# A change to a kernel

A Trainium2 kernel in raw Bass. Each change is traced through the code before it is run; then its result is given, and at the end why.

## The kernel

This version passes the check below.

~~~python
from contextlib import ExitStack
import concourse.bass as bass
from concourse import mybir
P = 128
ALU = mybir.AluOpType
ACT = mybir.ActivationFunctionType
F32 = mybir.dt.float32
F16 = mybir.dt.float16
BF16 = mybir.dt.bfloat16
I32 = mybir.dt.int32
AX_X = mybir.AxisListType.X
BIG = 3.0e38
LN_EPS = 1e-5
def gnn_two_layer_kernel(nc, x, src, src_cols, dst, edge_attr, eps, theta_t, theta_b, phi_t, phi_b, out):
    N, D = x.shape
    E = src.shape[0]
    COLS = -(-E // P)
    LAST = E - (P - 1) * COLS
    T = 31
    CHUNKS = COLS // T
    PAIRS = CHUNKS // 2
    A = -(-N // P)
    NT = N - (A - 1) * P
    FULL = (LAST // T) // 2
    assert COLS == CHUNKS * T and CHUNKS == 2 * PAIRS and FULL == PAIRS - 1 and 0 < LAST < COLS
    PB = 8
    TBL = 4
    Q = ((12, 12), (12, 12))
    G = tuple(tuple(T - q for q in pair) for pair in Q)
    QMAX = max(q for pair in Q for q in pair)
    SPLITS = 3
    H = -(-A // 2)
    BANK = 4
    BANKS = 3
    def odd_rows(q):
        return q // (q & -q)
    assert all(odd_rows(q) > 1 for pair in Q for q in pair) and QMAX <= BANK * BANKS and H * P <= 2048
    GROUPS = [(0, 5), (5, 9), (9, H)]
    NG = len(GROUPS)
    CENTRE = N // 2
    assert N - CENTRE <= 2048
    HALF = COLS // 2
    A2 = 2 * H
    assert A <= CHUNKS <= A2
    FIRST = [(0, H - H % 2), (H - H % 2, A)]
    WHOLE = A // PB * PB
    NODES = [(a, a + PB) for a in range(0, WHOLE - PB, PB)]
    NODES += [(a, min(a + TBL, A)) for a in range(WHOLE - PB, A, TBL)]
    table_d = [nc.dram_tensor(f"table{L}_d", (A * P, D), F32) for L in range(2)]
    key_d = nc.dram_tensor("key_d", (COLS * P,), F16)
    scan_d = [nc.dram_tensor(f"scan{L}_d", (P * COLS, D), F32) for L in range(2)]
    with ExitStack() as ctx:
        def sb(name, shape, dt=F32):
            return ctx.enter_context(nc.sbuf_tensor(name, shape, dt))
        def psum(name, shape):
            return ctx.enter_context(nc.psum_tensor(name, shape, F32))
        def sem(name):
            return ctx.enter_context(nc.semaphore(name))
        dst_i = sb("dst_i", [P, COLS], I32)
        src_i = sb("src_i", [P, COLS], I32)
        same = sb("same", [P, COLS])
        dst_c = sb("dst_c", [P, COLS], F16)
        mask = sb("mask", [P, COLS, 2], BF16)
        idx = [sb(f"idx{s}", [P, T], I32) for s in range(2)]
        gat = [sb(f"gat{s}", [P, G[0][s], D]) for s in range(2)]
        attr = [sb(f"attr{s}", [P, T, D]) for s in range(2)]
        msg = sb("msg", [P, D, T + 1])
        keep = sb("keep", [P, D, T + 1])
        state = [sb(f"state{s}", [P, D, T + 1]) for s in range(2)]
        rows = [sb(f"rows{s}", [P, T, D]) for s in range(2)]
        keyraw = [sb(f"keyraw{s}", [P, QMAX * P], F16) for s in range(2)]
        keyb = [sb(f"keyb{s}", [P, QMAX * (P + 2)], F16) for s in range(2)]
        onehot = sb("onehot", [P, H, QMAX * P], BF16)
        parts = sb("parts", [P, H, SPLITS, 2 * D], BF16)
        picked = sb("picked", [P, QMAX, 2, D])
        xin = sb("xin", [P, A, D])
        cen = sb("cen", [P, 2 * H, D])
        hid = sb("hid", [P, 2 * H, D])
        val = sb("val", [P, A, D])
        atab = sb("atab", [P, 2 * H, D])
        nstat = sb("nstat", [P, 4, A])
        hT = [sb(f"hT{g}", [65, PB * P]) for g in range(2)]
        wcat = sb("wcat", [65, 2 * D])
        eps_t = sb("eps_t", [P, 1])
        rowsel = sb("rowsel", [P, A2 * P], F16)
        fixsel = sb("fixsel", [P, A2 * P])
        iota_f = sb("iota_f", [P, P])
        pidx = sb("pidx", [P, 1])
        ident = sb("ident", [P, P])
        shift = sb("shift", [P, P])
        wrap = sb("wrap", [P, P])
        pidx_h = sb("pidx_h", [P, 1], F16)
        negj = sb("negj", [P, 1])
        node = sb("node", [P, A2])
        signs = sb("signs", [P, 2, A2])
        signed = sb("signed", [P, HALF], BF16)
        rowno = sb("rowno", [P, A2])
        last = sb("last", [P, 1])
        cum = sb("cum", [P, A])
        scratch = sb("scratch", [P, A])
        has = sb("has", [P, A])
        end_i = sb("end_i", [P, A], I32)
        edge_i = sb("edge_i", [P, 4], I32)
        edge = sb("edge", [P, 4])
        flag = sb("flag", [P, 8])
        through = [sb(f"through{L}", [P, D]) for L in range(2)]
        throughT = [sb(f"throughT{L}", [D, P]) for L in range(2)]
        trail = sb("trail", [P, D])
        trailT = sb("trailT", [D, P])
        carryT = sb("carryT", [D, P + 1])
        carry = sb("carry", [P, D + 1])
        fixpen = sb("fixpen", [P, A])
        banks = psum("banks", [P, 8, 512])
        ps_gat = [banks[:, BANKS * s:BANKS * (s + 1), :] for s in range(2)]
        ps_row, ps_small = banks[:, 6, :], banks[:, 7, :]
        ps_fix, ps_hT, ps_tab = banks[:, 0:4, :], banks[:, 4:6, :], banks[:, 6:8, :]
        edges_in = sem("edges_in")
        x_in = [sem(f"x_in{g}") for g in range(2)]
        cols_in = sem("cols_in")
        key_out = sem("key_out")
        key_in = [[sem(f"key_in{L}{s}") for s in range(2)] for L in range(2)]
        small_in = sem("small_in")
        w_in = sem("w_in")
        attr_in = [sem(f"attr_in{s}") for s in range(2)]
        table_out = [sem(f"table_out{L}") for L in range(2)]
        gathered = [[sem(f"gathered{L}{s}") for s in range(2)] for L in range(2)]
        stored = [[sem(f"stored{L}{s}") for s in range(2)] for L in range(2)]
        ends_in = [[sem(f"ends_in{L}{g}") for g in range(len(NODES))] for L in range(2)]
        out_done = sem("out_done")
        pads_set = sem("pads_set")
        iota_done = sem("iota_done")
        numbers_done = sem("numbers_done")
        flags_ready = sem("flags_ready")
        keep_set = sem("keep_set")
        consts_ready = sem("consts_ready")
        var_ready = sem("var_ready")
        std_ready = sem("std_ready")
        table_ready = [sem(f"table_ready{L}") for L in range(2)]
        idx_ready = [sem(f"idx_ready{L}") for L in range(2)]
        summed = [sem(f"summed{L}") for L in range(2)]
        keys_made = sem("keys_made")
        key_ready = [sem(f"key_ready{L}") for L in range(2)]
        onehot_ready = [sem(f"onehot_ready{L}") for L in range(2)]
        groups_done = [sem(f"groups_done{L}") for L in range(2)]
        psum_read = [sem(f"psum_read{L}") for L in range(2)]
        half_summed = sem("half_summed")
        part_cast = [[sem(f"part{n}_cast{L}") for n in range(SPLITS)] for L in range(2)]
        rest_ready = [sem(f"rest_ready{L}") for L in range(2)]
        rowsel_ready = sem("rowsel_ready")
        row_mm = sem("row_mm")
        row_read = sem("row_read")
        cum_ready = sem("cum_ready")
        msg_ready = [sem(f"msg_ready{L}") for L in range(2)]
        carried = [sem(f"carried{L}") for L in range(2)]
        scanned = [sem(f"scanned{L}") for L in range(2)]
        unpacked = [sem(f"unpacked{L}") for L in range(2)]
        cum_mm = sem("cum_mm")
        end_ready = sem("end_ready")
        trail_ready = sem("trail_ready")
        trail_mm = sem("trail_mm")
        carryT_ready = sem("carryT_ready")
        carry_mm = sem("carry_mm")
        carry_ready = sem("carry_ready")
        fix_mm = sem("fix_mm")
        hid_ready = sem("hid_ready")
        hT_mm = sem("hT_mm")
        hT_copied = sem("hT_copied")
        tab_mm = sem("tab_mm")
        tab_copied = sem("tab_copied")
        out_ready = sem("out_ready")
        chunk_begun = sem("chunk_begun")
        dve_step = sem("dve_step")
        blocks_ready = sem("blocks_ready")
        masks_ready = sem("masks_ready")
        block = ctx.enter_context(nc.Block())
        dst_rows = dst[0:(P - 1) * COLS].rearrange("(p t) -> p t", p=P - 1)
        attr_head = edge_attr[0:(P - 1) * COLS, :].rearrange("(p t) f -> p (t f)", p=P - 1)
        attr_full = bass.AP(edge_attr.tensor, 0, [[COLS * D, P], [1, LAST * D]])
        def full_cols(v):
            return bass.AP(v.tensor, 0, [[COLS, P], [1, LAST]])
        def scan_rows(L):
            return scan_d[L].ap().rearrange("(p t) f -> p (t f)", p=P)
        def node_rows(v):
            return v[0:(A - 1) * P, :].rearrange("(a b) f -> b a f", b=P)
        def key_view(L, s):
            rows_ = odd_rows(Q[L][s])
            w = Q[L][s] * P // rows_
            return keyb[s][:, 0:rows_ * (w + 2)].rearrange("p (r c) -> p r c", c=w + 2)[:, :, 0:w]
        def pair_view(tile, a, b):
            return tile[:, a:b + b % 2, :].rearrange("p (h z) f -> p h (z f)", z=2)
        block_i = msg[:].rearrange("p f t -> p (f t)").bitcast(I32)[:, 0:COLS]
        @block.sync
        def _(sp):
            sp.dma_start(rows[0][:].rearrange("p t f -> p (t f)").bitcast(I32)[:, 0:COLS],
                         src_cols.rearrange("c p -> (c p)").rearrange("(q c) -> q c", q=P)).then_inc(cols_in, 16)
            cut = FIRST[0][1]
            sp.dma_start(xin[:, 0:cut, :], node_rows(x)[:, 0:cut, :]).then_inc(x_in[0], 16)
            sp.dma_start(xin[:, cut:A - 1, :], node_rows(x)[:, cut:A - 1, :]).then_inc(x_in[1], 16)
            sp.wait_ge(pads_set, 1)
            sp.dma_start(xin[0:NT, A - 1, :], x[(A - 1) * P:N, :]).then_inc(x_in[1], 16)
            for tile, v in ((src_i, src), (dst_i, dst)):
                head = v[0:(P - 1) * COLS].rearrange("(p t) -> p t", p=P - 1)
                sp.dma_start(tile[:, 0:LAST], full_cols(v)).then_inc(edges_in, 16)
                sp.dma_start(tile[0:P - 1, LAST:COLS], head[:, LAST:COLS]).then_inc(edges_in, 16)
                if tile is src_i:
                    sp.wait_ge(keys_made, 1)
                    sp.dma_start(key_d.ap().rearrange("(q c) -> q c", q=P),
                                 rows[1][:].rearrange("p t f -> p (t f)").bitcast(F16)[:, 0:COLS]).then_inc(key_out, 16)
            def load_key(L, k, s):
                n = Q[L][s] * P
                sp.dma_start(keyraw[s][:, 0:n], key_d.ap()[bass.ds((k * T + G[L][s]) * P, n)].unsqueeze(0).to_broadcast([P, n])
                             ).then_inc(key_in[L][s], 16)
            sp.wait_ge(key_out, 16)
            for s in range(2):
                load_key(0, s, s)
            for s in range(2):
                sp.dma_start(attr[s][:].rearrange("p t f -> p (t f)"),
                             attr_full[:, s * T * D:(s + 1) * T * D]).then_inc(attr_in[s], 16)
            sp.dma_start(eps_t[:], eps.rearrange("(a b) -> a b", a=1).to_broadcast([P, 1])).then_inc(small_in, 16)
            last_first = dst[(P - 1) * COLS:(P - 1) * COLS + 1].rearrange("(a b) -> a b", a=1)
            with nc.allow_non_contiguous_dma(reason="one dst of each row"):
                sp.dma_start(edge_i[0:P - 1, 0:1], dst_rows[:, 0:1]).then_inc(small_in, 16)
                sp.dma_start(edge_i[P - 1:P, 0:1], last_first).then_inc(small_in, 16)
                sp.dma_start(edge_i[1:P, 1:2], dst_rows[:, COLS - 1:COLS]).then_inc(small_in, 16)
                sp.dma_start(edge_i[0:P - 1, 2:3], dst_rows[:, COLS - 1:COLS]).then_inc(small_in, 16)
                sp.dma_start(edge_i[0:P - 2, 3:4], dst_rows[1:P - 1, 0:1]).then_inc(small_in, 16)
                sp.dma_start(edge_i[P - 2:P - 1, 3:4], last_first).then_inc(small_in, 16)
            sp.dma_start(wcat[0:D, 0:D], phi_t).then_inc(w_in, 16)
            sp.dma_start(wcat[0:D, D:2 * D], theta_t).then_inc(w_in, 16)
            sp.dma_start(wcat[64:65, 0:D], phi_b.rearrange("(a b) -> a b", a=1)).then_inc(w_in, 16)
            sp.dma_start(wcat[64:65, D:2 * D], theta_b.rearrange("(a b) -> a b", a=1)).then_inc(w_in, 16)
            def store_chunk(L, i, s):
                sp.wait_ge(unpacked[L], 2 * i + s + 1)
                sp.dma_start(scan_rows(L)[:, bass.ds((2 * i + s) * T * D, T * D)],
                             rows[s][:].rearrange("p t f -> p (t f)")).then_inc(stored[L][s], 16)
            def store_table(L, tile, a, b, n):
                sp.wait_ge(table_ready[L], n)
                sp.dma_start(table_d[L].ap().rearrange("(a b) f -> b a f", b=P)[:, a:b, :], tile[:, a:b, :]).then_inc(table_out[L], 16)
            def next_key(L, i, s):
                sp.wait_ge(key_ready[L], 2 * i + s + 1)
                load_key(L, 2 * i + s + 2, s)
            for g, (a, b) in enumerate(FIRST):
                store_table(0, hid, a, b, g + 1)
            with sp.Fori(0, FULL - 1) as i:
                for s in range(2):
                    next_key(0, i, s)
                    sp.wait_ge(msg_ready[0], 2 * i + s + 1)
                    sp.dma_start(attr[s][:].rearrange("p t f -> p (t f)"),
                                 attr_full[:, bass.ds((2 * (i + 1) + s) * T * D, T * D)]).then_inc(attr_in[s], 16)
                    store_chunk(0, i, s)
            for s in range(2):
                c = 2 * FULL + s
                left = min(max(LAST - c * T, 0), T)
                next_key(0, FULL - 1, s)
                sp.wait_ge(msg_ready[0], c - 1)
                flat = attr[s][:].rearrange("p t f -> p (t f)")
                if left:
                    sp.dma_start(flat[:, 0:left * D], attr_full[:, c * T * D:(c * T + left) * D]).then_inc(attr_in[s], 16)
                sp.dma_start(flat[0:P - 1, left * D:T * D],
                             attr_head[:, (c * T + left) * D:(c + 1) * T * D]).then_inc(attr_in[s], 16)
                store_chunk(0, FULL - 1, s)
            for s in range(2):
                sp.wait_ge(key_ready[0], 2 * FULL + s + 1)
                load_key(1, s, s)
                store_chunk(0, FULL, s)
            for g, (a, b) in enumerate(NODES):
                store_table(1, cen, a, b, g + 1)
            with sp.Fori(0, PAIRS - 1) as i:
                for s in range(2):
                    next_key(1, i, s)
                    store_chunk(1, i, s)
            for s in range(2):
                store_chunk(1, PAIRS - 1, s)
            for g, (a, b) in enumerate(NODES):
                sp.wait_ge(out_ready, g + 1)
                if a < A - 1:
                    e = min(b, A - 1)
                    sp.dma_start(node_rows(out)[:, a:e, :], val[:, a:e, :]).then_inc(out_done, 16)
                if b == A:
                    sp.dma_start(out[(A - 1) * P:N, :], val[0:NT, A - 1, :]).then_inc(out_done, 16)
            sp.wait_ge(out_done, 16 * (sum(a < A - 1 for a, _ in NODES) + 1))
        @block.gpsimd
        def _(pool):
            nc.gpsimd.iota(pidx[:], [[0, 1]], base=0, channel_multiplier=1, allow_small_or_imprecise_dtypes=True)
            nc.gpsimd.iota(iota_f[:], [[1, P]], base=0, channel_multiplier=0, allow_small_or_imprecise_dtypes=True)
            nc.gpsimd.iota(node[:], [[P, A2]], base=0, channel_multiplier=1, allow_small_or_imprecise_dtypes=True
                           ).then_inc(iota_done, 1)
            nc.gpsimd.iota(fixsel[:], [[1, A2 * P]], base=0, channel_multiplier=0, allow_small_or_imprecise_dtypes=True
                           ).then_inc(numbers_done, 1)
            pool.wait_ge(blocks_ready, 1)
            nc.gpsimd.tensor_copy(mask[:, :, 1], block_i)
            nc.gpsimd.tensor_scalar(mask[:, :, 0], block_i, -1.0, 1.0, ALU.mult, ALU.add).then_inc(masks_ready, 1)
            def gather_chunk(L, i, s):
                pool.wait_ge(idx_ready[L], 2 * i + s + 1)
                pool.sem_inc(chunk_begun, 1)
                to = gat[s] if L == 0 else attr[s]
                for t in range(G[L][s]):
                    nc.gpsimd.indirect_dma_start(
                        out=to[:, t, :], out_offset=None, in_=table_d[L].ap(),
                        in_offset=bass.IndirectOffsetOnAxis(ap=idx[s][:, t:t + 1], axis=0),
                    ).then_inc(gathered[L][s], 16)
            for L in range(2):
                pool.wait_ge(table_out[L], 16 * len((FIRST, NODES)[L]))
                with pool.Fori(0, PAIRS) as i:
                    for s in range(2):
                        gather_chunk(L, i, s)
                for s in range(2):
                    pool.wait_ge(stored[L][s], 16 * PAIRS)
                pool.wait_ge(end_ready, 1)
                if L == 1:
                    pool.wait_ge(hid_ready, len(NODES))
                for g, (a0, a1) in enumerate(NODES):
                    for a in range(a0, a1):
                        nc.gpsimd.indirect_dma_start(
                            out=val[:, a, :], out_offset=None, in_=scan_d[L].ap(),
                            in_offset=bass.IndirectOffsetOnAxis(ap=end_i[:, a:a + 1], axis=0),
                        ).then_inc(ends_in[L][g], 16)
        @block.scalar
        def _(act):
            def load_idx(L, i, s):
                nc.scalar.copy(idx[s][:, 0:G[L][s]], src_i[:, bass.ds((2 * i + s) * T, G[L][s])]).then_inc(idx_ready[L], 1)
            def rebase_key(L, i, s):
                act.wait_ge(key_in[L][s], 16 * (i + 1))
                nc.scalar.activation(key_view(L, s), keyraw[s][:, 0:Q[L][s] * P].rearrange("p (r c) -> p r c", r=odd_rows(Q[L][s])),
                                     ACT.Identity, bias=negj[:]).then_inc(key_ready[L], 1)
            def root(n, a, b):
                act.wait_ge(var_ready, n)
                nc.scalar.activation(nstat[:, 3, a:b], nstat[:, 2, a:b], ACT.Sqrt).then_inc(std_ready, 1)
            def cast_part(L, g, n, tile, a, b):
                if n:
                    act.wait_ge(rest_ready[L], (SPLITS - 1) * g + n)
                nc.scalar.copy(parts[:, a // 2:-(-b // 2), n, :], pair_view(tile if n == 0 else atab, a, b)).then_inc(part_cast[L][n], 1)
            def count_row(k, half):
                act.wait_ge(row_mm, 2 * k + half + 1)
                if half == 0:
                    nc.scalar.copy(rowno[:, bass.ds(k, 1)], ps_row[:, HALF:HALF + 1])
                act.wait_ge(row_read, 2 * k + half + 1)
                nc.scalar.activation(signed[:], ps_row[:, 0:HALF], ACT.Sign, bias=node[:, bass.ds(k, 1)], scale=-1.0,
                                     accum_out=signs[:, half, bass.ds(k, 1)]).then_inc(row_read, 1)
            act.sem_inc(row_read, 1)
            act.wait_ge(edges_in, 64)
            for s in range(2):
                load_idx(0, 0, s)
            for g, (a, b) in enumerate(FIRST):
                root(g + 1, a, b)
            act.wait_ge(consts_ready, 1)
            rebase_key(0, 0, 0)
            act.wait_ge(table_ready[0], len(FIRST))
            for n in range(SPLITS):
                cast_part(0, 0, n, hid, 0, A)
            rebase_key(0, 0, 1)
            def rows_free(L, i):
                for s in range(2):
                    act.wait_ge(stored[L][s], 16 * (i + 1))
            def chunk(L, i, s, more):
                k = 2 * i + s
                nc.scalar.activation(keep[:, :, 1:T + 1], same[:, bass.ds(k * T, T)].unsqueeze(1).to_broadcast([P, D, T]), ACT.Copy,
                                     scale=(1.0, BIG)[L], bias=(0.0, -BIG)[L])
                if L == 0:
                    count_row(k, 0)
                act.wait_ge(summed[L], k + 1)
                if L == 1:
                    act.wait_ge(gathered[L][s], 16 * G[L][s] * (i + 1))
                if L == 0 and more:
                    load_idx(L, i + 1, s)
                nc.scalar.activation(msg[:, :, 1:T + 1].rearrange("p f t -> p t f"), attr[s][:],
                                     ACT.Relu if L == 0 else ACT.Copy).then_inc(msg_ready[L], 1)
                if L == 0:
                    count_row(k, 1)
                if more:
                    if L == 1:
                        act.wait_ge(msg_ready[L], k + 1)
                        load_idx(L, i + 1, s)
                    rebase_key(L, i + 1, s)
                act.wait_ge(scanned[L], k + 1)
                nc.scalar.copy(rows[s][:], state[s][:, :, 1:T + 1].rearrange("p f t -> p t f")).then_inc(unpacked[L], 1)
            def chunks(L):
                with act.Fori(0, PAIRS - 1) as i:
                    for s in range(2):
                        chunk(L, i, s, True)
                    rows_free(L, i)
                for s in range(2):
                    chunk(L, PAIRS - 1, s, False)
            act.wait_ge(flags_ready, 1)
            act.wait_ge(key_out, 16)
            chunks(0)
            for s in range(2):
                load_idx(1, 0, s)
                rebase_key(1, 0, s)
            def cast_rests(g):
                for n in range(1, SPLITS):
                    cast_part(1, g, n, cen, *NODES[g])
            root(3, *NODES[0])
            for g, (a, b) in enumerate(NODES):
                if g > 1:
                    cast_rests(g - 2)
                act.wait_ge(hT_mm, g + 1)
                nc.scalar.copy(hT[g % 2][0:D, 0:(b - a) * P].rearrange("f (k e) -> f k e", k=-(-(b - a) // TBL)),
                               ps_hT[0:D, 0:-(-(b - a) // TBL), 0:min(b - a, TBL) * P]).then_inc(hT_copied, 1)
                if g + 1 < len(NODES):
                    root(g + 4, *NODES[g + 1])
                act.wait_ge(tab_mm, g + 1)
                for z, tile in enumerate((cen, hid)):
                    n = min(b - a, TBL)
                    last_copy = nc.scalar.copy(
                        tile[:, a:b, :].rearrange("p (k a) f -> p k a f", a=n),
                        ps_tab[:, 0:(b - a) // n, 0:n * 2 * D].rearrange("p k (a c f) -> p k a c f", a=n, c=2)[:, :, :, z, :])
                last_copy.then_inc(table_ready[1], 1)
                act.wait_ge(table_ready[1], g + 1)
                cast_part(1, g, 0, cen, a, b)
            for g in range(len(NODES) - 2, len(NODES)):
                cast_rests(g)
            rows_free(0, PAIRS - 1)
            act.wait_ge(keep_set, 2)
            chunks(1)
        @block.vector
        def _(dve):
            steps = [0]
            def step(ins):
                steps[0] += 1
                ins.then_inc(dve_step, 1)
                dve.wait_ge(dve_step, steps[0])
            def over_features(v, n=A):
                return v.unsqueeze(2).to_broadcast([P, n, D])
            def layernorm_relu(n, a, b):
                x_, c, h = xin[:, a:b, :], cen[:, a:b, :], hid[:, a:b, :]
                total, mean, var, std = (nstat[:, j, a:b] for j in range(4))
                step(nc.vector.tensor_reduce(total, x_, AX_X, ALU.add))
                step(nc.vector.tensor_scalar(mean, total, 1.0 / D, None, ALU.mult))
                step(nc.vector.tensor_tensor(c, x_, over_features(mean, b - a), ALU.subtract))
                step(nc.vector.tensor_tensor(h, c, c, ALU.mult))
                step(nc.vector.tensor_reduce(total, h, AX_X, ALU.add))
                nc.vector.tensor_scalar(var, total, 1.0 / D, LN_EPS, ALU.mult, ALU.add).then_inc(var_ready, 1)
                dve.wait_ge(std_ready, n)
                step(nc.vector.reciprocal(mean, std))
                return nc.vector.scalar_tensor_tensor(h, c, 0.0, over_features(mean, b - a), ALU.max, ALU.mult)
            def take_rest(L, g, n, tile, a, b):
                dve.wait_ge(part_cast[L][n], g + 1)
                v = pair_view(tile if n == 0 else atab, a, b)
                nc.vector.tensor_tensor(pair_view(atab, a, b), v, parts[:, a // 2:-(-b // 2), n, :], ALU.subtract).then_inc(rest_ready[L], 1)
            nc.vector.memset(src_i[:, LAST:COLS], 0)
            nc.vector.memset(dst_i[:, LAST:COLS], N)
            nc.vector.memset(wcat[:], 0.0)
            nc.vector.memset(edge_i[:], -1)
            nc.vector.memset(xin[:, A - 1, :], 0.0).then_inc(pads_set, 1)
            nc.vector.memset(hid[:, A:A2, :], 0.0)
            dve.wait_ge(iota_done, 1)
            nc.vector.tensor_scalar(negj[:], pidx[:], -1.0, None, ALU.mult)
            nc.vector.tensor_copy(pidx_h[:], pidx[:])
            nc.vector.tensor_scalar(node[:], node[:], 0.5 - CENTRE, None, ALU.add).then_inc(consts_ready, 1)
            dve.wait_ge(cols_in, 16)
            cols_i = rows[0][:].rearrange("p t f -> p (t f)").bitcast(I32)[:, 0:COLS]
            low_i, high_i = (v[:].rearrange("p f t -> p (f t)").bitcast(I32)[:, 0:COLS] for v in state)
            keys = rows[1][:].rearrange("p t f -> p (t f)").bitcast(F16)[:, 0:COLS]
            nc.vector.tensor_scalar(low_i, cols_i, P - 1, None, ALU.bitwise_and)
            step(nc.vector.tensor_scalar(high_i, cols_i, 8, 7, ALU.logical_shift_right, ALU.logical_shift_left))
            nc.vector.tensor_tensor(keys, high_i, low_i, ALU.add).then_inc(keys_made, 1)
            for g, (a, b) in enumerate(FIRST):
                dve.wait_ge(x_in[g], 16 * (g + 1))
                layernorm_relu(g + 1, a, b).then_inc(table_ready[0], 1)
            dve.wait_ge(edges_in, 64)
            nc.vector.tensor_scalar(block_i, src_i[:], P, 7, ALU.bitwise_and, ALU.logical_shift_right).then_inc(blocks_ready, 1)
            def onehot_of(L, s, h):
                return nc.vector.tensor_scalar(onehot[:, h, 0:Q[L][s] * P], key_view(L, s), float(h * P), None, ALU.is_equal)
            def onehots(L, k, s):
                dve.wait_ge(key_ready[L], k + 1)
                for j, (a, b) in enumerate(GROUPS):
                    dve.wait_ge(groups_done[L], NG * k + j + 1)
                    for h in range(a, b):
                        last_one = onehot_of(L, s, h)
                    last_one.then_inc(onehot_ready[L], 1)
            dve.sem_inc(psum_read[0], 2)
            dve.sem_inc(psum_read[1], 2)
            dve.wait_ge(key_ready[0], 1)
            for j, (a, b) in enumerate(GROUPS):
                for h in range(a, b):
                    last_one = onehot_of(0, 0, h)
                    if h < SPLITS - 1:
                        take_rest(0, 0, h, hid, 0, A)
                last_one.then_inc(onehot_ready[0], 1)
            dve.wait_ge(small_in, 16 * 7)
            dve.wait_ge(numbers_done, 1)
            nc.vector.tensor_copy(last[:], dst_i[:, COLS - 1:COLS])
            step(nc.vector.tensor_copy(edge[:], edge_i[:]))
            step(nc.vector.tensor_scalar(rowsel[:], fixsel[:], edge[:, 1:2], None, ALU.is_ge))
            nc.vector.tensor_scalar(dst_c[:], dst_i[:], float(-CENTRE), None, ALU.add)
            nc.vector.scalar_tensor_tensor(rowsel[:], fixsel[:], last[:], rowsel[:], ALU.is_lt, ALU.mult).then_inc(rowsel_ready, 1)
            nc.vector.memset(same[:, 0:1], 0.0)
            nc.vector.tensor_tensor(same[:, 1:COLS], dst_i[:, 1:COLS], dst_i[:, 0:COLS - 1], ALU.is_equal).then_inc(flags_ready, 1)
            nc.vector.memset(state[1][:, :, T], 0.0)
            step(nc.vector.memset(keep[:, :, 0], 0.0))
            dve.wait_ge(masks_ready, 1)
            def constants():
                for h in hT:
                    step(nc.vector.memset(h[:], 0.0))
                    nc.vector.memset(h[64:65, :], 1.0)
                nc.vector.memset(carryT[:, 0:1], 0.0)
                nc.vector.memset(carry[:, D:D + 1], 1.0)
                nc.vector.tensor_scalar(ident[:], iota_f[:], pidx[:], None, ALU.is_equal)
                nc.vector.tensor_scalar(shift[:], iota_f[:], -1.0, pidx[:], ALU.add, ALU.is_equal)
                step(nc.vector.tensor_scalar(wrap[:], iota_f[:], float(P - 1), pidx[:], ALU.add, ALU.is_equal))
                step(nc.vector.tensor_scalar(eps_t[:], eps_t[:], 1.0, None, ALU.add))
                step(nc.vector.scalar_tensor_tensor(xin[:], hid[:, 0:A, :], eps_t[:], xin[:], ALU.mult, ALU.add))
                dve.wait_ge(w_in, 64)
                nc.vector.tensor_tensor(wcat[0:D, 0:D], wcat[0:D, 0:D], wcat[0:D, D:2 * D], ALU.subtract)
            def cut_segments():
                step(nc.vector.tensor_tensor(flag[:, 0:1], edge[:, 0:1], edge[:, 1:2], ALU.is_equal))
                step(nc.vector.tensor_tensor(flag[:, 1:2], edge[:, 0:1], edge[:, 2:3], ALU.is_equal))
                step(nc.vector.tensor_tensor(flag[:, 2:3], edge[:, 0:1], edge[:, 3:4], ALU.is_equal))
                step(nc.vector.tensor_tensor(flag[:, 3:4], flag[:, 0:1], flag[:, 1:2], ALU.mult))
                step(nc.vector.tensor_tensor(flag[:, 4:5], flag[:, 3:4], flag[:, 2:3], ALU.mult))
                step(nc.vector.tensor_tensor(flag[:, 5:6], flag[:, 0:1], flag[:, 4:5], ALU.subtract))
                step(nc.vector.tensor_scalar(flag[:, 6:7], edge[:, 0:1], 1.0, None, ALU.add))
                step(nc.vector.tensor_tensor(flag[:, 6:7], flag[:, 6:7], flag[:, 5:6], ALU.mult))
                step(nc.vector.tensor_scalar(flag[:, 6:7], flag[:, 6:7], -1.0, None, ALU.add))
                step(nc.vector.tensor_scalar(fixsel[:], fixsel[:], flag[:, 6:7], None, ALU.is_equal))
                step(nc.vector.tensor_copy(through[0][:], flag[:, 3:4].to_broadcast([P, D])))
                step(nc.vector.tensor_scalar(through[1][:], through[0][:], BIG, -BIG, ALU.mult, ALU.add))
            def scan_chunk(L, i, s):
                k = 2 * i + s
                dve.wait_ge(msg_ready[L], k + 1)
                nc.vector.tensor_copy(msg[:, :, 0], state[1 - s][:, :, T]).then_inc(carried[L], 1)
                dve.wait_ge(carried[L], k + 1)
                ops = (ALU.mult, ALU.add) if L == 0 else (ALU.add, ALU.max)
                flat = [v[:].rearrange("p f t -> p (f t)") for v in (state[s], keep, msg)]
                nc.vector.tensor_tensor_scan(flat[0], flat[1], flat[2], 0.0, *ops).then_inc(scanned[L], 1)
                dve.wait_ge(scanned[L], k + 1)
            def pick(L, i, s):
                k = 2 * i + s
                dve.wait_ge(groups_done[L], NG * (k + 2))
                q = Q[L][s]
                m = mask[:, bass.ds(k * T + G[L][s], q), :].rearrange("p q z -> p (q z)")
                for a, b in ((0, q // BANK), (q // BANK, -(-q // BANK))):
                    if a < b:
                        n = min(q - a * BANK, (b - a) * BANK)
                        c = n // (b - a) * 2
                        ins = nc.vector.tensor_tensor(
                            picked[:, a * BANK:a * BANK + n, :, :].rearrange("p (g q) z f -> p g (q z) f", g=b - a),
                            ps_gat[s][:, a:b, 0:c * D].rearrange("p g (c f) -> p g c f", f=D),
                            m[:, 2 * a * BANK:2 * (a * BANK + n)].rearrange("p (g c) -> p g c", c=c)
                            .unsqueeze(3).to_broadcast([P, b - a, c, D]), ALU.mult)
                ins.then_inc(psum_read[L], 1)
                dve.wait_ge(psum_read[L], k + 3)
            def sum_chunk(L, i, s, attr_dmas):
                k = 2 * i + s
                own, q = attr[s][:, G[L][s]:T, :], Q[L][s]
                if L == 0:
                    pick(L, i, s)
                    dve.wait_ge(attr_in[s], 16 * (i + attr_dmas))
                    nc.vector.tensor_tensor(own, own, picked[:, 0:q, 0, :], ALU.add).then_inc(half_summed, 1)
                    dve.wait_ge(half_summed, k + 1)
                    nc.vector.tensor_tensor(own, own, picked[:, 0:q, 1, :], ALU.add)
                    dve.wait_ge(gathered[0][s], 16 * G[L][s] * (i + 1))
                    theirs = attr[s][:, 0:G[L][s], :]
                    nc.vector.tensor_tensor(theirs, theirs, gat[s][:], ALU.add).then_inc(summed[L], 1)
                else:
                    pick(L, i, s)
                    nc.vector.tensor_tensor(own, picked[:, 0:q, 0, :], picked[:, 0:q, 1, :], ALU.add).then_inc(summed[L], 1)
            def layer(L):
                with dve.Fori(0, PAIRS - 1) as i:
                    for s in range(2):
                        onehots(L, 2 * i + s + 1, 1 - s)
                        sum_chunk(L, i, s, 1)
                        scan_chunk(L, i, s)
                i = PAIRS - 1
                for s in range(2):
                    if s == 0:
                        onehots(L, 2 * i + 1, 1)
                    if L == 0:
                        (constants, cut_segments)[s]()
                    sum_chunk(L, i, s, 2 if 0 < LAST - (2 * FULL + s) * T < T else 1)
                    scan_chunk(L, i, s)
            layer(0)
            dve.wait_ge(row_read, 2 * CHUNKS + 1)
            step(nc.vector.tensor_tensor(cum[:], signs[:, 0, 0:A], signs[:, 1, 0:A], ALU.add))
            step(nc.vector.tensor_scalar(cum[:], cum[:], 0.5, COLS / 2.0, ALU.mult, ALU.add))
            step(nc.vector.tensor_scalar(scratch[:], rowno[:, 0:A], float(COLS), None, ALU.mult))
            nc.vector.tensor_tensor(cum[:], cum[:], scratch[:], ALU.add).then_inc(cum_ready, 1)
            dve.wait_ge(cum_ready, 1)
            step(nc.vector.tensor_scalar(scratch[:], cum[:], -1.0, 0.0, ALU.add, ALU.max))
            nc.vector.tensor_copy(end_i[:], scratch[:]).then_inc(end_ready, 1)
            dve.wait_ge(cum_mm, 1)
            step(nc.vector.tensor_tensor(has[:], cum[:], ps_row[:, 0:A], ALU.subtract))
            step(nc.vector.tensor_scalar(has[:], has[:], 0.0, 1.0, ALU.max, ALU.min))
            def stitch(L):
                nc.vector.tensor_copy(trail[:], state[1][:, :, T]).then_inc(trail_ready, 1)
                dve.wait_ge(trail_mm, L + 1)
                nc.vector.tensor_copy(trailT[:], ps_small[0:D, 0:P])
                step(nc.vector.tensor_copy(throughT[L][:], ps_small[0:D, P:2 * P]))
                ops = (ALU.mult, ALU.add) if L == 0 else (ALU.add, ALU.max)
                nc.vector.tensor_tensor_scan(carryT[:, 1:P + 1], throughT[L][:], trailT[:], 0.0, *ops).then_inc(carryT_ready, 1)
                dve.wait_ge(carry_mm, L + 1)
                nc.vector.tensor_copy(carry[:, 0:D], ps_small[:, 0:D]).then_inc(carry_ready, 1)
            def fix(a, b):
                n = b - a
                o = a % PB * (D + 1)
                return ps_fix[:, a // PB, o:o + n * (D + 1)].rearrange("p (a f) -> p a f", a=n)
            def take_rests(g):
                for n in range(SPLITS - 1):
                    take_rest(1, g, n, cen, *NODES[g])
            stitch(0)
            nc.vector.memset(cen[:, A:A2, :], 0.0)
            onehots(1, 0, 0)
            dve.wait_ge(fix_mm, 1)
            for a in range(0, A, PB):
                b = min(a + PB, A)
                step(nc.vector.tensor_tensor(xin[:, a:b, :], xin[:, a:b, :], fix(a, b)[:, :, 0:D], ALU.add))
            for g, (a, b) in enumerate(NODES):
                dve.wait_ge(ends_in[0][g], 16 * (b - a))
                v = val[:, a:b, :]
                step(nc.vector.tensor_tensor(v, v, over_features(has[:, a:b], b - a), ALU.mult))
                step(nc.vector.tensor_tensor(xin[:, a:b, :], xin[:, a:b, :], v, ALU.add))
                layernorm_relu(g + 3, a, b).then_inc(hid_ready, 1)
                if g > 1:
                    take_rests(g - 2)
            for g in range(len(NODES) - 2, len(NODES)):
                take_rests(g)
            nc.vector.memset(keep[:, :, 0], -BIG)
            nc.vector.memset(state[1][:, :, T], 0.0).then_inc(keep_set, 2)
            layer(1)
            stitch(1)
            dve.wait_ge(fix_mm, 2)
            for g, (a, b) in enumerate(NODES):
                n = b - a
                c, f, ps = cen[:, a:b, :], fixpen[:, a:b], fix(a, b)
                step(nc.vector.tensor_scalar(f, ps[:, :, D], BIG, -BIG, ALU.mult, ALU.add))
                step(nc.vector.tensor_tensor(c, ps[:, :, 0:D], f.unsqueeze(2).to_broadcast([P, n, D]), ALU.add))
            for g, (a, b) in enumerate(NODES):
                v, c = val[:, a:b, :], cen[:, a:b, :]
                dve.wait_ge(ends_in[1][g], 16 * (b - a))
                step(nc.vector.tensor_tensor(v, v, c, ALU.max))
                step(nc.vector.tensor_tensor(v, v, hid[:, a:b, :], ALU.add))
                step(nc.vector.tensor_tensor(v, v, over_features(has[:, a:b], b - a), ALU.mult))
                nc.vector.tensor_tensor(v, v, xin[:, a:b, :], ALU.add).then_inc(out_ready, 1)
        @block.tensor
        def _(pe):
            def find_row(k, half):
                pe.wait_ge(rowsel_ready, 1)
                pe.wait_ge(row_read, 2 * k + half + 1)
                sel, cols = rowsel[:, bass.ds(k * P, P)], slice(half * HALF, (half + 1) * HALF)
                if half == 0:
                    nc.tensor.matmul(ps_row[:, HALF:HALF + 1], sel, pidx_h[:], start=True, stop=True)
                nc.tensor.matmul(ps_row[:, 0:HALF], sel, dst_c[:, cols], start=True, stop=True).then_inc(row_mm, 1)
            for L in range(2):
                pe.sem_inc(groups_done[L], NG)
            def gather_chunk(L, i, s):
                k = 2 * i + s
                for j, (a, b) in enumerate(GROUPS):
                    pe.wait_ge(onehot_ready[L], NG * k + j + 1)
                    if j == 0:
                        pe.wait_ge(psum_read[L], k + 1)
                    for h in range(a, b):
                        w = D * min(A - 2 * h, 2)
                        for q in range(Q[L][s]):
                            for n in range(SPLITS):
                                o = q % BANK * 2 * D
                                last_one = nc.tensor.matmul(
                                    ps_gat[s][:, q // BANK, o:o + w], onehot[:, h, q * P:(q + 1) * P], parts[:, h, n, 0:w],
                                    start=(h == 0 and q % BANK == 0 and n == 0),
                                    stop=(h == H - 1 and n == SPLITS - 1 and (q % BANK == BANK - 1 or q == Q[L][s] - 1)))
                    last_one.then_inc(groups_done[L], 1)
                    if L == 0 and j:
                        find_row(k, j - 1)
            def layer(L):
                for n in range(SPLITS):
                    pe.wait_ge(part_cast[L][n], (1, len(NODES))[L])
                with pe.Fori(0, PAIRS) as i:
                    for s in range(2):
                        gather_chunk(L, i, s)
            def stitch(L):
                pe.wait_ge(trail_ready, L + 1)
                nc.tensor.transpose(ps_small[0:D, 0:P], trail[:], ident[:])
                nc.tensor.transpose(ps_small[0:D, P:2 * P], through[L][:], ident[:]).then_inc(trail_mm, 1)
                pe.wait_ge(carryT_ready, L + 1)
                nc.tensor.transpose(ps_small[:, 0:D], carryT[:, 0:P], ident[0:D, 0:D]).then_inc(carry_mm, 1)
                pe.wait_ge(carry_ready, L + 1)
                for a in range(A):
                    o = (a % PB) * (D + 1)
                    last_one = nc.tensor.matmul(ps_fix[:, a // PB, o:o + D + 1], fixsel[:, a * P:(a + 1) * P], carry[:],
                                                start=True, stop=True)
                last_one.then_inc(fix_mm, 1)
            layer(0)
            pe.wait_ge(cum_ready, 1)
            nc.tensor.matmul(ps_row[:, 0:A], shift[:], cum[:], start=True, stop=False)
            nc.tensor.matmul(ps_row[:, 1:A], wrap[:], cum[:, 0:A - 1], start=False, stop=True).then_inc(cum_mm, 1)
            stitch(0)
            for g, (a, b) in enumerate(NODES):
                pe.wait_ge(hid_ready, g + 1)
                if g:
                    pe.wait_ge(hT_copied, g)
                for n in range(b - a):
                    last_one = nc.tensor.transpose(ps_hT[0:D, n // TBL, n % TBL * P:(n % TBL + 1) * P], hid[:, a + n, :], ident[:])
                last_one.then_inc(hT_mm, 1)
                pe.wait_ge(hT_copied, g + 1)
                if g:
                    pe.wait_ge(table_ready[1], g)
                for n in range(b - a):
                    o = n % TBL * 2 * D
                    last_one = nc.tensor.matmul(ps_tab[:, n // TBL, o:o + 2 * D], hT[g % 2][:, n * P:(n + 1) * P], wcat[:],
                                                start=True, stop=True)
                last_one.then_inc(tab_mm, 1)
            layer(1)
            stitch(1)
def kernel(x, src, dst, edge_attr_48, L0_gnn_eps, L1_gnn_theta_w, L1_gnn_theta_b, L1_gnn_phi_w, L1_gnn_phi_b):
    import numpy as _np
    import concourse.bacc as _bacc
    from concourse import mybir as _mybir
    from concourse.bass_utils import run_bass_kernel_spmd as _run
    src = _np.asarray(src)
    runs = _np.zeros((P, -(-src.shape[0] // P)), src.dtype)
    runs.reshape(-1)[: src.shape[0]] = src
    ins = {
        "x": x, "src": src, "src_cols": runs.T, "dst": dst, "edge_attr": edge_attr_48, "eps": L0_gnn_eps,
        "theta_t": _np.asarray(L1_gnn_theta_w).T, "theta_b": L1_gnn_theta_b,
        "phi_t": _np.asarray(L1_gnn_phi_w).T, "phi_b": L1_gnn_phi_b,
    }
    nc = _bacc.Bacc("TRN2", target_bir_lowering=False, num_devices=1)
    arrays, args = {}, []
    for name, a in ins.items():
        a = _np.ascontiguousarray(a)
        arrays[f"in_{name}_dram"] = a
        args.append(nc.dram_tensor(f"in_{name}_dram", a.shape, _mybir.dt.from_np(a.dtype), kind="ExternalInput").ap())
    out = nc.dram_tensor("out_dram", tuple(_np.shape(x)), F32, kind="ExternalOutput").ap()
    gnn_two_layer_kernel(nc, *args, out)
    r = _run(nc, [arrays], core_ids=[0])
    return r.results[0]["out_dram"]
~~~

## The check

Each version is built for the chip and then run in the instruction-level simulator with its race detector on. The run must end, and the outputs must be finite and agree with the reference within bounds. A version can fail by a data race, a semaphore race, a deadlock, NaN or inf, wrong values, a read of memory that it has not written, or a refusal by the build. The simulator fills memory that was never written with NaN and refuses most reads of bytes that still belong to an earlier tile. The race detector takes semaphore waits and drains, with what follows from them, as order. Queue order serves between TensorE's matmuls and transposes, except in the row-tile case below; on another engine it does not order a compute instruction's write after an earlier compute instruction's read, whatever the distance. It also counts as data races, when nothing orders them, two engines on one PSUM bank and 32-partition quadrant, reads included; two matmuls from different row tiles of one tiling mode into one bank and quadrant; and two Pool instructions in which different Q7 cores both read or both write the same 16 partitions, the cores being counted from each operand's start partition. A wait on an engine's compute instruction covers its earlier compute instructions. Most reads of SBUF or PSUM bytes last written under another tensor's name are refused, padding included.

## Change 1, to the kernel above

~~~diff
--- before.py
+++ after.py
@@ -35,17 +35,18 @@
     def odd_rows(q):
         return q // (q & -q)
     assert all(odd_rows(q) > 1 for pair in Q for q in pair) and QMAX <= BANK * BANKS and H * P <= 2048
+    FIRST = [(0, H - H % 2), (H - H % 2, A)]
+    WHOLE = A // PB * PB
+    NODES = [(a, a + PB) for a in range(0, WHOLE - PB, PB)]
+    NODES += [(a, min(a + TBL, A)) for a in range(WHOLE - PB, A, TBL)]
     GROUPS = [(0, 5), (5, 9), (9, H)]
     NG = len(GROUPS)
+    assert 2 * GROUPS[0][1] <= FIRST[0][1]
     CENTRE = N // 2
     assert N - CENTRE <= 2048
     HALF = COLS // 2
     A2 = 2 * H
     assert A <= CHUNKS <= A2
-    FIRST = [(0, H - H % 2), (H - H % 2, A)]
-    WHOLE = A // PB * PB
-    NODES = [(a, a + PB) for a in range(0, WHOLE - PB, PB)]
-    NODES += [(a, min(a + TBL, A)) for a in range(WHOLE - PB, A, TBL)]
     table_d = [nc.dram_tensor(f"table{L}_d", (A * P, D), F32) for L in range(2)]
     key_d = nc.dram_tensor("key_d", (COLS * P,), F16)
     scan_d = [nc.dram_tensor(f"scan{L}_d", (P * COLS, D), F32) for L in range(2)]
@@ -145,7 +146,7 @@
         psum_read = [sem(f"psum_read{L}") for L in range(2)]
         half_summed = sem("half_summed")
         part_cast = [[sem(f"part{n}_cast{L}") for n in range(SPLITS)] for L in range(2)]
-        rest_ready = [sem(f"rest_ready{L}") for L in range(2)]
+        rest_ready = [[sem(f"rest{n}_ready{L}") for n in range(SPLITS - 1)] for L in range(2)]
         rowsel_ready = sem("rowsel_ready")
         row_mm = sem("row_mm")
         row_read = sem("row_read")
@@ -172,6 +173,7 @@
         dve_step = sem("dve_step")
         blocks_ready = sem("blocks_ready")
         masks_ready = sem("masks_ready")
+        hT_set = sem("hT_set")
         block = ctx.enter_context(nc.Block())
         dst_rows = dst[0:(P - 1) * COLS].rearrange("(p t) -> p t", p=P - 1)
         attr_head = edge_attr[0:(P - 1) * COLS, :].rearrange("(p t) f -> p (t f)", p=P - 1)
@@ -287,6 +289,11 @@
                            ).then_inc(iota_done, 1)
             nc.gpsimd.iota(fixsel[:], [[1, A2 * P]], base=0, channel_multiplier=0, allow_small_or_imprecise_dtypes=True
                            ).then_inc(numbers_done, 1)
+            for g in range(2):
+                nc.gpsimd.memset(hT[g][:], 0.0).then_inc(hT_set, 1)
+                pool.wait_ge(hT_set, 2 * g + 1)
+                nc.gpsimd.memset(hT[g][64:65, :], 1.0).then_inc(hT_set, 1)
+                pool.wait_ge(hT_set, 2 * g + 2)
             pool.wait_ge(blocks_ready, 1)
             nc.gpsimd.tensor_copy(mask[:, :, 1], block_i)
             nc.gpsimd.tensor_scalar(mask[:, :, 0], block_i, -1.0, 1.0, ALU.mult, ALU.add).then_inc(masks_ready, 1)
@@ -328,7 +335,7 @@
                 nc.scalar.activation(nstat[:, 3, a:b], nstat[:, 2, a:b], ACT.Sqrt).then_inc(std_ready, 1)
             def cast_part(L, g, n, tile, a, b):
                 if n:
-                    act.wait_ge(rest_ready[L], (SPLITS - 1) * g + n)
+                    act.wait_ge(rest_ready[L][n - 1], g + 1)
                 nc.scalar.copy(parts[:, a // 2:-(-b // 2), n, :], pair_view(tile if n == 0 else atab, a, b)).then_inc(part_cast[L][n], 1)
             def count_row(k, half):
                 act.wait_ge(row_mm, 2 * k + half + 1)
@@ -341,13 +348,14 @@
             act.wait_ge(edges_in, 64)
             for s in range(2):
                 load_idx(0, 0, s)
-            for g, (a, b) in enumerate(FIRST):
-                root(g + 1, a, b)
+            root(1, *FIRST[0])
             act.wait_ge(consts_ready, 1)
             rebase_key(0, 0, 0)
-            act.wait_ge(table_ready[0], len(FIRST))
-            for n in range(SPLITS):
-                cast_part(0, 0, n, hid, 0, A)
+            root(2, *FIRST[1])
+            for g, (a, b) in enumerate(FIRST):
+                act.wait_ge(table_ready[0], g + 1)
+                for n in range(SPLITS):
+                    cast_part(0, g, n, hid, a, b)
             rebase_key(0, 0, 1)
             def rows_free(L, i):
                 for s in range(2):
@@ -387,13 +395,9 @@
             for s in range(2):
                 load_idx(1, 0, s)
                 rebase_key(1, 0, s)
-            def cast_rests(g):
-                for n in range(1, SPLITS):
-                    cast_part(1, g, n, cen, *NODES[g])
             root(3, *NODES[0])
+            act.wait_ge(hT_set, 4)
             for g, (a, b) in enumerate(NODES):
-                if g > 1:
-                    cast_rests(g - 2)
                 act.wait_ge(hT_mm, g + 1)
                 nc.scalar.copy(hT[g % 2][0:D, 0:(b - a) * P].rearrange("f (k e) -> f k e", k=-(-(b - a) // TBL)),
                                ps_hT[0:D, 0:-(-(b - a) // TBL), 0:min(b - a, TBL) * P]).then_inc(hT_copied, 1)
@@ -408,8 +412,9 @@
                 last_copy.then_inc(table_ready[1], 1)
                 act.wait_ge(table_ready[1], g + 1)
                 cast_part(1, g, 0, cen, a, b)
-            for g in range(len(NODES) - 2, len(NODES)):
-                cast_rests(g)
+            for n in range(1, SPLITS):
+                for g, (a, b) in enumerate(NODES):
+                    cast_part(1, g, n, cen, a, b)
             rows_free(0, PAIRS - 1)
             act.wait_ge(keep_set, 2)
             chunks(1)
@@ -437,7 +442,7 @@
             def take_rest(L, g, n, tile, a, b):
                 dve.wait_ge(part_cast[L][n], g + 1)
                 v = pair_view(tile if n == 0 else atab, a, b)
-                nc.vector.tensor_tensor(pair_view(atab, a, b), v, parts[:, a // 2:-(-b // 2), n, :], ALU.subtract).then_inc(rest_ready[L], 1)
+                nc.vector.tensor_tensor(pair_view(atab, a, b), v, parts[:, a // 2:-(-b // 2), n, :], ALU.subtract).then_inc(rest_ready[L][n], 1)
             nc.vector.memset(src_i[:, LAST:COLS], 0)
             nc.vector.memset(dst_i[:, LAST:COLS], N)
             nc.vector.memset(wcat[:], 0.0)
@@ -475,8 +480,9 @@
             for j, (a, b) in enumerate(GROUPS):
                 for h in range(a, b):
                     last_one = onehot_of(0, 0, h)
-                    if h < SPLITS - 1:
-                        take_rest(0, 0, h, hid, 0, A)
+                    if h % (SPLITS + 1) < SPLITS - 1 and h // (SPLITS + 1) < len(FIRST):
+                        g = h // (SPLITS + 1)
+                        take_rest(0, g, h % (SPLITS + 1), hid, *FIRST[g])
                 last_one.then_inc(onehot_ready[0], 1)
             dve.wait_ge(small_in, 16 * 7)
             dve.wait_ge(numbers_done, 1)
@@ -491,9 +497,6 @@
             step(nc.vector.memset(keep[:, :, 0], 0.0))
             dve.wait_ge(masks_ready, 1)
             def constants():
-                for h in hT:
-                    step(nc.vector.memset(h[:], 0.0))
-                    nc.vector.memset(h[64:65, :], 1.0)
                 nc.vector.memset(carryT[:, 0:1], 0.0)
                 nc.vector.memset(carry[:, D:D + 1], 1.0)
                 nc.vector.tensor_scalar(ident[:], iota_f[:], pidx[:], None, ALU.is_equal)
@@ -595,9 +598,6 @@
                 n = b - a
                 o = a % PB * (D + 1)
                 return ps_fix[:, a // PB, o:o + n * (D + 1)].rearrange("p (a f) -> p a f", a=n)
-            def take_rests(g):
-                for n in range(SPLITS - 1):
-                    take_rest(1, g, n, cen, *NODES[g])
             stitch(0)
             nc.vector.memset(cen[:, A:A2, :], 0.0)
             onehots(1, 0, 0)
@@ -611,10 +611,9 @@
                 step(nc.vector.tensor_tensor(v, v, over_features(has[:, a:b], b - a), ALU.mult))
                 step(nc.vector.tensor_tensor(xin[:, a:b, :], xin[:, a:b, :], v, ALU.add))
                 layernorm_relu(g + 3, a, b).then_inc(hid_ready, 1)
-                if g > 1:
-                    take_rests(g - 2)
-            for g in range(len(NODES) - 2, len(NODES)):
-                take_rests(g)
+            for n in range(SPLITS - 1):
+                for g, (a, b) in enumerate(NODES):
+                    take_rest(1, g, n, cen, a, b)
             nc.vector.memset(keep[:, :, 0], -BIG)
             nc.vector.memset(state[1][:, :, T], 0.0).then_inc(keep_set, 2)
             layer(1)
@@ -649,6 +648,8 @@
                     pe.wait_ge(onehot_ready[L], NG * k + j + 1)
                     if j == 0:
                         pe.wait_ge(psum_read[L], k + 1)
+                    if L == 0 and j == 1:
+                        pe.wait_ge(part_cast[0][SPLITS - 1], len(FIRST))
                     for h in range(a, b):
                         w = D * min(A - 2 * h, 2)
                         for q in range(Q[L][s]):
~~~

### Trace

1. The diff, in order.
   - `FIRST`, `WHOLE` and `NODES` move above `GROUPS`, and an assert is added.
   - `rest_ready[L]` becomes two semaphores per layer, and `hT_set` is added.
   - Pool gains four memsets of `hT` with waits.
   - `cast_part` waits on `rest_ready[L][n - 1]`.
   - The ACT prologue: `root(2)` comes after `rebase_key`, and casts go per `FIRST` group.
   - ACT layer 1: `cast_rests` goes, `hT_set` is awaited, and the remaining casts run after the loop.
   - `take_rest` increments `rest_ready[L][n]`, and its layer-0 calls sit at other `h`.
   - `constants()` loses the `hT` memsets.
   - DVE layer 1: `take_rests` becomes a loop after the nodes.
   - PE gains a wait at `j == 1` of layer 0.

2. Names and the assert. `H`, `A`, `P`, `PB` and `TBL` are all set above the new place. `(9, H)` must be non-empty for the PE loop to have its own last matmul, so H is at least 10. H=10 gives `FIRST[0][1]`=10, H=11 gives 10, H=13 gives 12. `2 * GROUPS[0][1]` = 10 holds in each. Three more semaphores on roughly a hundred stay under the 256 on the core, of which some are reserved. N is not printed; H=13, A=25 serves as a sample below, with `FIRST` = (0,12),(12,25).

3. Pool memsets. Each `hT[g]` has 65 partitions, and `memset(hT[g][:], 0.0)` then `memset(hT[g][64:65, :], 1.0)` overlap on partition 64. The second starts at 64, so its cores are counted anew. Are two cores writing one block unordered? The Trainium skill's GPSIMD page says consecutive Pool instructions are no barrier between cores. Between them stands `pool.wait_ge(hT_set, 2 * g + 1)`, and after the second `2 * g + 2`. Values run 1,2,3,4 with each awaited before the next instruction. The following `tensor_copy` to `mask` also starts after the wait for 4. The preceding iotas start at partition 0 with the same core mapping as the first memset. Both operands are SBUF, legal for Pool.

4. Who reads `hT`? ACT writes `hT[g % 2][0:D, ...]` after `act.wait_ge(hT_set, 4)`, placed before the loop, so no zeroing can fall on copied data. PE reads all 65 rows after `pe.wait_ge(hT_copied, g + 1)`. That copy follows ACT's wait, so the ones row and the zero rows are ordered through ACT. No read precedes a write, and the name is unchanged.

5. What went with the removed lines in `constants()`: two `step` waits on DVE. The next instructions write `carryT` and `carry` by memset, and `ident`, `shift`, `wrap` from `iota_f` and `pidx`, which Pool wrote before `iota_done`. `wrap` and `eps_t` still have their `step`, ahead of the update of `xin`; `hid` dates from long-awaited work. `steps[0]` is counted while building, outside any `Fori`, so targets stay consistent.

6. ACT prologue against deadlock. ACT does `root(1)`, waits `consts_ready`, then `rebase_key(0, 0, 0)` waits `key_in[0][0]`. Could DVE be stuck on `std_ready` 2 while ACT waits for the key? The key load needs `keys_made`, which DVE issues before either layernorm, and `consts_ready` comes earlier still. So the key arrives independently, and `root(2)` follows `var_ready` 2. DVE then reaches `key_ready[0]` ≥ 1, already raised.

7. Layer-0 rests. The condition `h % 4 < 2 and h // 4 < 2` selects h=0 (g0,n0), h=1 (g0,n1), h=4 (g1,n0), h=5 (g1,n1); h=8 gives quotient 2 and stops.
   - ACT: `table_ready` ≥ 1, cast n0 (`part_cast[0][0]`=1).
   - DVE at h=0 passes, `rest_ready[0][0]`=1; ACT casts n1.
   - DVE at h=1 passes, `rest_ready[0][1]`=1; ACT casts n2, then with `table_ready` ≥ 2 casts g1 n0, raising `part_cast[0][0]` to 2.
   - DVE at h=4 and h=5 mirrors that with 2.
   
   DVE awaits nothing from PE here, so the chain ends. Each write of `atab` for n1 follows ACT's cast from the same slice, by the `part_cast[0][1]` wait; that also orders its read of the n0 result.

8. Slices. g0 covers columns 0:12, `parts` 0:6; g1 covers 12:26 through `b + b % 2`, `parts` 6:13. `hid` has 26 columns and column 25 was zeroed before `table_ready`. The even cut makes groups disjoint, so g1's DVE writes cannot touch what ACT reads of g0.

9. Group 0's signal. At h=4 `last_one` is the one-hot, and `take_rest` is issued before `last_one.then_inc(onehot_ready[0], 1)`. Does the increment land on the wrong instruction? `last_one` still names one-hot 4, which has no other increment; the signal covers h 0..4, as group 0 needs. One-hots 5..8 get theirs from h=8.

10. PE reading `parts`. `layer(0)` waits every `part_cast[0][n]` ≥ 1, that is `parts` 0:6. Group 0 reads h=0..4: covered. At `j == 1` it reads h=5..8, of which 6..8 belong to g1. `pe.wait_ge(part_cast[0][SPLITS - 1], len(FIRST))` asks for 2, the last layer-0 cast; ACT's earlier casts are covered by it. Later trips find it already 2. Group 2 follows on the same queue. ACT writing 6:13 while group 0 reads 0:5 shares no bytes.

11. Layer 1. Take the five nodes (0,8),(8,16),(16,20),(20,24),(24,25). ACT's loop casts n0 for all, then n1 for g=0..4, then n2. DVE after its loop takes n0 for g=0..4, awaiting `part_cast[1][0]` ≥ g+1, then n1, awaiting `part_cast[1][1]` ≥ g+1. First trip: ACT's n1 cast needs `rest_ready[1][0]` ≥ 1, given by DVE's first. Middle: g=2 needs 3 on each. Last: 5. DVE never needs ACT to be past n1 at g, and ACT never needs a later rest than DVE can issue.
   
   Could ACT's loop stall without interleaving? It needs `hT_mm`, `var_ready` and `tab_mm`; DVE's node loop waits only on `std_ready`, `ends_in` and its steps. At g=0 ACT runs `root(4)`, which DVE's second layernorm requests: it matches.

12. Waits lost with `cast_rests`. Reuse of `hT[g % 2]` at g=2 is still behind `tab_mm` ≥ 2. `parts` of layer 0 is read out by PE before `tab_mm`, so rewriting is ordered. `atab` of layer 0 was read by ACT before its layer-1 casts that DVE awaits. `layer(1)` on PE awaits 5 on all three `part_cast`, and `keep_set` still follows all DVE rests. The later write of `cen` by `fix` comes after `layer(1)`.

13. Weighing. No race, cycle or unwritten read was found. The riskiest new access is PE reading `parts` 6 and up in group 1 after a start on half the table; `pe.wait_ge(part_cast[0][SPLITS - 1], len(FIRST))` closes it. Next is the pair of Pool writes on partition 64, closed by `pool.wait_ge(hT_set, 2 * g + 1)`. The forecast is a pass.

Verdict before the run: it passes the check (chance of passing: 91 in 100).

### Result

The version passed the check.

## Why change 1 passed

A near version failed with a data race:

~~~text
RaceCondition: Serialization hazard (Pool instruction with Q7 core 0 writing SBUF partitions 64-79 then Pool instruction with Q7 core 4 writing SBUF partitions 64-79): the earlier instruction is Pool instruction #11 and engine Pool is only synchronized with Pool instructions through #10 when the current instruction issues; two Q7 cores both reading, or both writing, the same 16 SBUF partitions at the same time can corrupt data and hang the Pool engine (seen on trn2 hardware). Make the Pool engine wait for the earlier instruction's completion before it issues the current one.
Earlier instruction:
[cut]
~~~

From that version to this one:

~~~diff
--- before.py
+++ after.py
@@ -174,5 +174,4 @@
         blocks_ready = sem("blocks_ready")
         masks_ready = sem("masks_ready")
-        hT_zeroed = sem("hT_zeroed")
         hT_set = sem("hT_set")
         block = ctx.enter_context(nc.Block())
@@ -292,7 +291,8 @@
                            ).then_inc(numbers_done, 1)
             for g in range(2):
-                nc.gpsimd.memset(hT[g][:], 0.0).then_inc(hT_zeroed, 1)
-                pool.wait_ge(hT_zeroed, g + 1)
+                nc.gpsimd.memset(hT[g][:], 0.0).then_inc(hT_set, 1)
+                pool.wait_ge(hT_set, 2 * g + 1)
                 nc.gpsimd.memset(hT[g][64:65, :], 1.0).then_inc(hT_set, 1)
+                pool.wait_ge(hT_set, 2 * g + 2)
             pool.wait_ge(blocks_ready, 1)
             nc.gpsimd.tensor_copy(mask[:, :, 1], block_i)
@@ -397,5 +397,5 @@
                 rebase_key(1, 0, s)
             root(3, *NODES[0])
-            act.wait_ge(hT_set, 2)
+            act.wait_ge(hT_set, 4)
             for g, (a, b) in enumerate(NODES):
                 act.wait_ge(hT_mm, g + 1)
~~~

The likeliest place to break was the new Pool memsets of `hT`. `nc.gpsimd.memset(hT[g][64:65, :], 1.0)` starts at partition 64, so core 0 serves partitions 64-79. A Pool instruction starting at partition 0 has core 4 serve the same 16.

Four such changes of start occur: zeros to ones within `hT[0]`, ones of `hT[0]` to zeros of `hT[1]`, zeros to ones within `hT[1]`, and ones of `hT[1]` to the copy into `mask`. `pool.wait_ge(hT_set, 2 * g + 1)` orders the first and third; `pool.wait_ge(hT_set, 2 * g + 2)` orders the second and fourth.

The near version had only a wait between zeros and ones, `pool.wait_ge(hT_zeroed, g + 1)`. No Pool wait covered either ones memset before the next Pool memset or copy was issued. Its message reports core 0 writing 64-79 and then core 4 writing 64-79, with Pool synchronized only through #10 and the earlier instruction being #11. The earlier one is thus a ones memset, likely that of `hT[0]`, and the later one likely the zeroing of `hT[1]`; the pair is not named. They are different tensors, so shared partitions decide, not shared bytes.

The deciding rule is in the message: two Q7 cores must not both write the same 16 partitions unordered. The Trainium skill's GPSIMD page adds that consecutive Pool instructions are no barrier between cores. The pass itself settles nothing about a chip.

The trace in hindsight. The forecast was right. Step 3 decided it: it recounted the cores from partition 64, ran `hT_set` through 1, 2, 3, 4, and noted that the copy into `mask` starts only after the wait for 4. Recounted and confirmed: three more semaphores in step 2; the rests at h=0, 1, 4 and 5 in step 7; `parts` 6 to 8 read by group 1 in step 10; five nodes and `root(4)` in step 11. The result settles the doubts about a cycle in the reordered casts and about the half-filled table, in the simulator only. The sample A=25 in step 2 is a guess, since N is not printed; steps 8, 10, 11 and 12 use it.

To carry over. When work on a partition slice that does not start at 0 is moved to Pool, recount the Q7 cores from each operand's start and check for a wait both before and after that instruction, even where the neighbouring Pool instruction writes another tensor.
